# A change to a kernel

A Trainium2 kernel in raw Bass for eight cores. Each change is traced through the code before it is run; then its result is given, and at the end why.

## The inputs

From the reference program:

~~~python
kernel_name = 'mk_seq_preln_d1_jaxref_4096_05d227'
def setup_inputs(seed: int = 0):
    np.random.seed(seed)
    _w = jnp.asarray
    def _L0_attn_setup():
        import jax, jax.numpy as jnp
        import numpy as np
        DIM = 4096
        N_HEADS = 32
        HEAD_DIM = DIM // N_HEADS
        key = jax.random.key(seed)
        k0, k1, k2, k3, k4 = jax.random.split(key, 5)
        B, T = (2, 2048)
        x = jax.random.normal(k0, (B, T, DIM), dtype=jnp.float32)
        s = 1.0 / np.sqrt(DIM)
        wq = jax.random.normal(k1, (DIM, DIM), dtype=jnp.float32) * s
        wk = jax.random.normal(k2, (DIM, HEAD_DIM), dtype=jnp.float32) * s
        wv = jax.random.normal(k3, (DIM, HEAD_DIM), dtype=jnp.float32) * s
        wo = jax.random.normal(k4, (DIM, DIM), dtype=jnp.float32) * s
        return {'x': x, 'wq': wq, 'wk': wk, 'wv': wv, 'wo': wo}
    _L0_attn_in = _L0_attn_setup()
    def _L0_ffn_setup():
        import jax, jax.numpy as jnp
        import numpy as np
        B, S, D, O, E, R = (2, 4096, 4096, 4096, 8, 16)
        TOP_K = 2
        SCALING = 32.0 / 16.0
        key = jax.random.key(seed)
        k = jax.random.split(key, 6)
        x = jax.random.normal(k[0], (B, S, D), dtype=jnp.float32)
        W_base = jax.random.normal(k[1], (O, D), dtype=jnp.float32) * 0.02
        b_base = jax.random.normal(k[2], (O,), dtype=jnp.float32) * 0.02
        W_router = jax.random.normal(k[3], (E, D), dtype=jnp.float32) * 0.01
        lora_A = jax.random.normal(k[4], (E, R, D), dtype=jnp.float32) * (1.0 / np.sqrt(D))
        lora_B = jax.random.normal(k[5], (E, O, R), dtype=jnp.float32) * 0.02
        return {'x': x, 'W_base': W_base, 'b_base': b_base, 'W_router': W_router, 'lora_A': lora_A, 'lora_B': lora_B}
    _L0_ffn_in = _L0_ffn_setup()
    _d = {
        "L0_attn_x": _L0_attn_in["x"],
        "L0_attn_wq": _L0_attn_in["wq"],
        "L0_attn_wk": _L0_attn_in["wk"],
        "L0_attn_wv": _L0_attn_in["wv"],
        "L0_attn_wo": _L0_attn_in["wo"],
        "L0_ffn_W_base": _L0_ffn_in["W_base"],
        "L0_ffn_b_base": _L0_ffn_in["b_base"],
        "L0_ffn_W_router": _L0_ffn_in["W_router"],
        "L0_ffn_lora_A": _L0_ffn_in["lora_A"],
        "L0_ffn_lora_B": _L0_ffn_in["lora_B"],
    }
    _x0 = _d["L0_attn_x"]
    _d["L0_attn_x"] = jax.random.normal(jax.random.fold_in(jax.random.key(seed), 1), (1, 8192, 4096), dtype=_x0.dtype)
    del _x0
    return _d
~~~

## The kernel

This version passes the check below. Parts that the changes do not touch are left out, as marked.

~~~python
import contextlib
import numpy as np
import ml_dtypes
import concourse.bass as bass
import concourse.mybir as mybir
from concourse.bass_utils import run_bass_kernel_spmd
from concourse.alu_op_type import AluOpType as OP
F32 = mybir.dt.float32
BF16 = mybir.dt.bfloat16
AF = mybir.ActivationFunctionType
bf = ml_dtypes.bfloat16
D = 4096
T = 8192
NCHUNK = 32
NGROUP = 16
NEARLY = 8
NENT = 64
SCALE = 1.0 / float(np.sqrt(128.0))
SHIFT = -10.0
MASKED = -30000.0
NU = 8
EPS = 1e-5
NB = 4
NL = 5
LOW, HIGH = range(0, 4), range(4, 8)
UNITS = ([(s, tt) for s in range(6) for tt in range(8)]
# ... lines 27 to 29 left out
UNIT_OF = {u: n for n, u in enumerate(UNITS)}
FINAL_UNIT = [max(n for n, u in enumerate(UNITS) if u[0] == s) for s in range(16)]
QUARTER_UNIT = [UNIT_OF[(7, 3)] - 1 + (10 * k) // 16 for k in range(16)] + [
    UNIT_OF[(8, 0)] + (3 * k) // 4 for k in range(16)]
QUARTERS_AT = {n: [k for k in range(32) if QUARTER_UNIT[k] == n] for n in QUARTER_UNIT}
ROUTER_AT = {QUARTER_UNIT[4 * tt + 3] + 1: tt for tt in range(8)}
EXPERT_AT = {QUARTER_UNIT[4 * tt + 3] + 2: tt for tt in range(8)}
def n_batches(e):
    return e // 2 + 1
FIRST_BATCH = [sum(n_batches(x) for x in range(e)) for e in range(NENT + 1)]
NBATCH = FIRST_BATCH[NENT]
BATCHES = [(e, [j for j in (2 * b, 2 * b + 1) if j <= e]) for e in range(NENT) for b in range(n_batches(e))]
POS = [sum(2 * ((n_batches(x) + 1) // 2) for x in range(e)) + i for e in range(NENT) for i in range(n_batches(e))]
AT_POS = {p: b for b, p in enumerate(POS)}
def before_in_slot(b):
    p = POS[b] - NU
    while p >= 0 and p not in AT_POS:
        p -= NU
    return AT_POS.get(p)
def sums_of(e):
    n, first = (e + 1) // 4, FIRST_BATCH[e]
    parts = max(1, (n + 3) // 4)
    out = []
    for i in range(parts):
        size = n // parts + (i < n % parts)
        rest = (e + 1) % 4 if i == parts - 1 else 0
        out.append((e, first, size, rest >= 2, rest % 2 == 1))
        first += 2 * size
    return out
SUMS = [x for e in range(NENT) for x in sums_of(e)]
SUMS_BY = [sum(1 for x in SUMS if x[0] < e) for e in range(NENT + 1)]
def last_batch(k):
    e, first, size, pair, single = SUMS[k]
    return first + 2 * size + pair + single - 1
STEPS = [(k, i) for k in range(len(SUMS)) for i in range(1, max(SUMS[k][2], 1) + 1)]
def is_end(n):
    k, i = STEPS[n]
    return i == max(SUMS[k][2], 1)
END_STEP = {STEPS[n][0]: n for n in range(len(STEPS)) if is_end(n)}
STEP_OF = {}
# ... lines 70 to 74 left out
def sum_ticks():
    add, den, inv = [], [], []
    for n, (k, i) in enumerate(STEPS):
        e, first = SUMS[k][0], SUMS[k][1]
        if not is_end(n):
            add.append(first + 2 * i + 1)
            continue
        slack = 5 if e >= 12 else 3
        a = max(last_batch(k), den[k - NRED] if k >= NRED else 0)
        add.append(a)
        d = max(a + slack, den[-1] + 1 if k else 0)
        if k == SUMS_BY[e] and e >= 1:
            d = max(d, inv[e - 1][0] + (3 if e >= 12 else 1))
        den.append(d)
        if k == SUMS_BY[e + 1] - 1:
            inv.append((d, d + 1) if e >= 12 else (d, d))
            assert e + 2 >= NENT or inv[e][1] <= FIRST_BATCH[e + 2] + 1
    for b in range(NBATCH):
        old = before_in_slot(b)
        assert old is None or add[STEP_OF[old]] < b
    assert add == sorted(add)
    return add, den, inv
NRED = 4
ADD_TICK, DEN_TICK, INV_TICK = sum_ticks()
WINDOW = 117
WINDOW_0 = 12
SQUARES_AT = {1 + 4 * part: part for part in range(8)}
STAT_AT = {4 + 4 * part: part for part in range(8)}
STAT_COPY_AT, MEAN_AT, MEAN_COPY_AT, MEAN_SQUARE_AT, VARIANCE_AT = 33, 35, 36, 38, 40
KEY_AT = {43 + c: c for c in range(NCHUNK)}
INVERSE_AT, SCALED_MEAN_AT, KEYS_AT = 44, 47, 75
VALUE_AT = {77 + c: c for c in range(NCHUNK)}
VALUES_AT, TRANSPOSES_AT, VALUE_COPY_AT = 109, 112, 113
def late_tick(tick):
    return NEARLY + (tick - WINDOW_0) // WINDOW, (tick - WINDOW_0) % WINDOW
HALVES = [(0, 0), (1, 0), (0, 1), (1, 1)] + [(ot, hh) for ot in range(2, 32) for hh in range(2)]
LAST_HALF = {ot: i for i, (ot, hh) in enumerate(HALVES)}
EARLY_QUARTER = {2 + (29 * j) // 16: j for j in range(4 * NEARLY)}
# ... lines 113 to 124 left out
def build_nc():
    nc = bass.Bass("TRN2", target_bir_lowering=False)
    xown = nc.dram_tensor("xown", [1024, D], F32, kind="ExternalInput").ap()
    xt = nc.dram_tensor("xt", [NGROUP, 128, NCHUNK * 512], F32, kind="ExternalInput").ap()
    wqh = nc.dram_tensor("wqh", [32, 128, D], F32, kind="ExternalInput").ap()
    wkvh = nc.dram_tensor("wkvh", [128, NCHUNK * 256], F32, kind="ExternalInput").ap()
    woh = nc.dram_tensor("woh", [8, 128, NCHUNK * 512], F32, kind="ExternalInput").ap()
    wbh = nc.dram_tensor("wbh", [8, 128, NCHUNK * 512], F32, kind="ExternalInput").ap()
    bbase = nc.dram_tensor("bbase", [1, D], F32, kind="ExternalInput").ap()
    wra_in = nc.dram_tensor("wra", [128, NCHUNK * 136], F32, kind="ExternalInput").ap()
    bflat = nc.dram_tensor("bflat", [128, D], F32, kind="ExternalInput").ap()
    ident_in = nc.dram_tensor("identc", [128, 128], BF16, kind="ExternalInput").ap()
    diag_in = nc.dram_tensor("diagc", [128, 512], BF16, kind="ExternalInput").ap()
    pad_in = nc.dram_tensor("padc", [128, 512], BF16, kind="ExternalInput").ap()
    sel_in = nc.dram_tensor("selc", [128, 256], F32, kind="ExternalInput").ap()
    out_d = nc.dram_tensor("out", [1024, D], F32, kind="ExternalOutput").ap()
    x2scr = nc.dram_tensor("x2scr", [1024, D], F32).ap()
    held = contextlib.ExitStack()
    def left(stack, name, shape, dtype):
        return stack.enter_context(nc.sbuf_tensor(name, shape, dtype, side="left"))
    def right(stack, name, shape, dtype):
        return stack.enter_context(nc.sbuf_tensor(name, shape, dtype, side="right"))
    with held:
# ... lines 148 to 151 left out
        ones = left(held, "ones", [128, 128], BF16)
        eps_t = left(held, "epst", [128, 1], F32)
        shift = left(held, "shift", [128, 1], F32)
# ... lines 155 to 162 left out
        KV = left(held, "KV", [128, 16384], BF16)
# ... lines 164 to 176 left out
        p3 = contextlib.ExitStack()
        uring = right(p3, "uring", [128, NU * 1024], BF16)
        red = [right(p3, f"red{i}", [128, 512], BF16) for i in range(NRED)]
        sinv = right(p3, "sinv", [128, 512], F32)
        inv16 = right(p3, "inv16", [128, 16], F32)
        p3.close()
        pk.close()
        p4 = contextlib.ExitStack()
# ... lines 185 to 219 left out
        def wkv_early(c, v):
            base = 4096 if c < 16 else 12288 - 4096
            return KV[:, base + c * 256 + v * 128:base + c * 256 + (v + 1) * 128]
        def wkv_late(c, v):
            return xnT[:, 24576 + c * 256 + v * 128:24576 + c * 256 + (v + 1) * 128]
        def key_tile(j):
            return KV[:, j * 128:(j + 1) * 128]
        def value_tile(j):
            return KV[:, 8192 + j * 128:8192 + (j + 1) * 128]
        def u_t(b, n, at=0):
            s = (POS[b] % NU) * 1024 + at * 512
            return uring[:, s:s + n * 512]
        big = [held.enter_context(nc.psum_tensor(f"big{i}", [128, 1024], F32)) for i in range(2)]
        bank = [held.enter_context(nc.psum_tensor(f"bank{i}", [128, 512], F32)) for i in range(4)]
        qps = [big[0][:, 0:512], big[0][:, 512:1024]]
        kps = [big[1][:, 0:512], big[1][:, 512:1024]]
        vps = [bank[0][:], bank[1][:]]
        ppv = vps
        den = bank[2][:]
        kvb = bank[3][:]
        ptx = [p[:].bitcast(BF16) for p in bank]
        yps = [big[0][:, 0:512], big[0][:, 512:1024], big[1][:, 0:512], big[1][:, 512:1024]]
        ptq = [bank[0][:].bitcast(BF16), bank[1][:].bitcast(BF16)]
        pr = bank[2][:, 0:136]
        pth = bank[3][:, 0:64].bitcast(BF16)
        def stat_bank(g):
            return den if g < NEARLY else kvb
        def k_bank(g):
            return kps[g % 2] if g < NEARLY else kvb
        def v_bank(g):
            return vps[g % 2] if g < NEARLY else kvb
# ... lines 251 to 254 left out
        def sem(name):
            return semstack.enter_context(nc.semaphore(f"sem_{name}"))
        with semstack:
# ... lines 258 to 270 left out
            d_mm, d_var, a_lnk, a_rsk, d_mr = (sem(n) for n in ("d_mm", "d_var", "a_lnk", "a_rsk", "d_mr"))
            p_k, d_kr, d_k, p_v, d_vr, d_v, p_vt, a_vt = (
                sem(n) for n in ("p_k", "d_kr", "d_k", "p_v", "d_vr", "d_v", "p_vt", "a_vt"))
            p_sc, a_exp, p_pv, d_t, d_red, p_den, d_rec, d_ri, d_rb, d_raw = (
                sem(n) for n in ("p_sc", "a_exp", "p_pv", "d_t", "d_red", "p_den", "d_rec", "d_ri", "d_rb", "d_raw"))
            c_w = [sem(f"c_w{i}") for i in range(3)]
            c_res = [sem(f"c_res{i}") for i in range(2)]
            c_sum = [sem(f"c_sum{i}") for i in range(2)]
# ... lines 279 to 286 left out
            def after_setup(e):
                e.wait_ge(c_setup, 16)
                e.wait_ge(g_const, 4)
            def after_attention(e):
                e.wait_ge(p_pv, NBATCH)
                e.wait_ge(p_den, len(SUMS))
                e.wait_ge(d_raw, NENT)
                e.wait_ge(a_vt, NGROUP)
            def stored(e, s, tt):
                n = UNIT_OF[(s, tt)]
                e.wait_ge(c_sum[n % 2], 16 * (n // 2 + 1))
            def pe(t):
                after_setup(t)
                def own_quarter(n):
                    tt, q = n // 4, n % 4
                    if q == 0:
                        t.wait_ge(a_ap, tt + 1)
                    if n >= 4:
                        e, m = (a_te, d_te)[n % 2], n // 2 - 1
                        t.wait_ge(e, m)
                    for c in range(8):
                        ins = t.transpose(ptx[n % 4][:, c * 128:(c + 1) * 128],
                                          xnb[tt % 2][:, (8 * q + c) * 128:(8 * q + c + 1) * 128], ident[:])
                    ins.then_inc(p_tx, 1)
                def weight_sums():
                    t.wait_ge(c_wkv, 32)
                    for v in range(2):
                        for c in range(NCHUNK):
                            ins = t.matmul(kvb[:, v:v + 1], wkv_early(c, v), ones[:, 0:1],
                                           start=(c == 0), stop=(c == NCHUNK - 1))
                    ins.then_inc(p_S, 1)
                def stat_part(g, part, xs):
                    t.wait_ge(d_sq, 8 * (g - NEARLY) + part + 1)
# ... lines 320 to 345 left out
                def mean_square(g):
                    if g >= NEARLY:
                        t.wait_ge(a_mu, g + 1)
                        t.matmul(stat_bank(g), sel[:, 128:256], kA[:], start=True, stop=True).then_inc(p_ex, 1)
                        return
                    t.wait_ge(d_as, 32 * (g + 1))
                    if g >= 1:
                        t.wait_ge(d_var, g)
                    t.matmul(stat_bank(g), mean_w, kC[:], start=True, stop=True).then_inc(p_ex, 1)
                def value_transposes(g):
                    t.wait_ge(d_v, g + 1)
                    for i in range(4):
                        ins = t.transpose(kvb.bitcast(BF16)[:, i * 128:(i + 1) * 128],
                                          vT[:, i * 128:(i + 1) * 128], ident[:])
                    ins.then_inc(p_vt, 1)
# ... lines 361 to 413 left out
                def late_part(tick):
                    g, o = late_tick(tick)
                    if not NEARLY <= g < NGROUP:
                        return
                    if o in STAT_AT:
                        part = STAT_AT[o]
                        jq = 4 * (g - NEARLY) + part // 2
                        t.wait_ge(c_xl[jq % NL], 16 * (jq // NL + 1))
                        if part == 0:
                            t.wait_ge(a_vt, g)
                        stat_part(g, part, xl[jq % NL])
                    if o == MEAN_AT:
                        mean(g)
                    if o == MEAN_SQUARE_AT:
                        mean_square(g)
                    if o in KEY_AT:
                        c = KEY_AT[o]
                        if c == 0:
                            t.wait_ge(c_wkvl, 16)
                            t.wait_ge(d_var, g + 1)
                        jq = 4 * (g - NEARLY) + c // 8
                        ins = t.matmul(kvb, wkv_late(c, 0), xl[jq % NL][:, (c % 8) * 512:(c % 8 + 1) * 512],
                                       start=(c == 0), stop=(c == NCHUNK - 1))
                        if c == NCHUNK - 1:
                            ins.then_inc(p_k, 1)
                    if o in VALUE_AT:
                        c = VALUE_AT[o]
                        if c == 0:
                            t.wait_ge(d_kr, g + 1)
                        jq = 4 * (g - NEARLY) + c // 8
                        ins = t.matmul(kvb, wkv_late(c, 1), xl[jq % NL][:, (c % 8) * 512:(c % 8 + 1) * 512],
                                       start=(c == 0), stop=(c == NCHUNK - 1))
                        if c % 8 == 7:
                            ins.then_inc(p_vq, 1)
                    if o == TRANSPOSES_AT:
                        value_transposes(g)
                def scores(b):
                    e, tiles = BATCHES[b]
                    if b == 0:
                        t.wait_ge(a_q, 64)
                        t.wait_ge(c_mask, 32)
                    if b == 1:
                        t.wait_ge(d_k, NEARLY)
                    if b >= 2:
                        t.wait_ge(a_exp, b - 1)
                    if e % 4 == 0 and e in tiles:
                        t.wait_ge(d_k, e // 4 + 1)
                        t.wait_ge(a_vt, e // 4 + 1)
                    for i, j in enumerate(tiles):
                        to = big[b % 2][:, i * 512:(i + 1) * 512]
                        masks = [m for m, on in ((padneg, j == 0), (diagneg, j == e)) if on]
                        ins = t.matmul(to, key_tile(j), qr[:, 4096 + e * 512:4096 + (e + 1) * 512],
                                       start=True, stop=not masks)
                        for m in masks:
                            ins = t.matmul(to, ident[:], m[:], start=False, stop=m is masks[-1])
                    ins.then_inc(p_sc, 1)
                def weighted(b):
                    e, tiles = BATCHES[b]
                    t.wait_ge(a_exp, b + 1)
                    if b == FIRST_BATCH[e] and e >= 2:
                        t.wait_ge(d_raw, e - 1)
                    if b == 0:
                        t.wait_ge(d_v, NEARLY)
                    for i, j in enumerate(tiles):
                        ins = t.matmul(ppv[e % 2], value_tile(j), u_t(b, 1, i),
                                       start=(j == 0), stop=(j == e))
                    ins.then_inc(p_pv, 1)
                def denominators(k):
                    e = SUMS[k][0]
                    t.wait_ge(d_red, END_STEP[k] + 1)
                    if k == SUMS_BY[e] and e >= 1:
                        t.wait_ge(d_rec, e)
                    if k == 0:
                        t.wait_ge(d_var, NEARLY)
                    t.matmul(den, ones[:], red[k % NRED][:], start=(k == SUMS_BY[e]),
                             stop=(k == SUMS_BY[e + 1] - 1)).then_inc(p_den, 1)
                done = 0
                for b in range(NBATCH + 4):
                    if b < NBATCH:
                        scores(b)
                    if 2 <= b < NBATCH + 2:
                        weighted(b - 2)
                    while done < len(SUMS) and DEN_TICK[done] <= b:
                        denominators(done)
                        done += 1
                    if b < NBATCH:
                        late_part(b)
                while done < len(SUMS):
                    denominators(done)
                    done += 1
                def quarter(n):
                    t.wait_ge(a_ap2, n + 1)
                    if n >= 2:
                        t.wait_ge(d_te2, n - 1)
                    for c in range(8):
                        ins = t.transpose(ptq[n % 2][:, c * 128:(c + 1) * 128],
                                          xn2q[n % 2][:, c * 128:(c + 1) * 128], ident[:])
                    ins.then_inc(p_tx2, 1)
                def router(tt):
                    if tt == 0:
                        t.wait_ge(c_wra, 16)
                    t.wait_ge(d_te2, 4 * tt + 4)
                    if tt >= 1:
                        t.wait_ge(a_lgx, tt)
                        t.wait_ge(d_hw, tt)
                    for c in range(NCHUNK):
                        ins = t.matmul(pr, raw3[:, tt, c * 128:(c + 1) * 128], wra3[:, c, :],
                                       start=(c == 0), stop=(c == NCHUNK - 1))
                    ins.then_inc(p_r, 1)
                def expert_transpose(tt):
                    t.wait_ge(d_hw, tt + 1)
                    if tt >= 1:
                        t.wait_ge(a_ht, tt)
                    t.transpose(pth, hw[:], ident[:]).then_inc(p_ht, 1)
                t.wait_ge(a_exp, NBATCH)
                for n, (s, tt) in enumerate(UNITS):
                    for k in QUARTERS_AT.get(n, ()):
                        quarter(k)
                    if n in ROUTER_AT:
                        router(ROUTER_AT[n])
# ... lines 534 to 536 left out
                    if s == 0:
                        t.wait_ge(d_raw, 8 * tt + 8)
                    if n >= NB:
                        t.wait_ge(d_y, n - NB + 1)
# ... lines 541 to 544 left out
                    if s >= 8:
# ... lines 546 to 548 left out
                        ins = t.matmul(yps[n % NB], h_wT[:, tt * 128:(tt + 1) * 128],
                                       bbf[:, (s - 8) * 512:(s - 7) * 512], start=False, stop=True)
                    ins.then_inc(p_y, 1)
            def act(s):
                after_setup(s)
# ... lines 554 to 568 left out
                def own_copy(n):
                    tt, q = n // 4, n % 4
                    s.wait_ge(p_tx, n + 1)
                    s.copy(xnT3[:, 8 * q:8 * q + 8, tt * 128:(tt + 1) * 128],
                           ptx[n % 4].rearrange("p (c n) -> p c n", c=8)).then_inc(a_te, 1)
                def copy_query(hid):
                    ot, hh = HALVES[hid]
                    s.wait_ge(p_q, hid + 1)
                    s.copy(qr[:, 4096 + hh * 16384:4096 + (hh + 1) * 16384].rearrange(
                               "p (k h r) -> p k h r", k=32, h=32)[:, :, ot, :],
                           qps[hid % 2].rearrange("p (k r) -> p k r", k=32)).then_inc(a_q, 1)
                def early_squares(j, r):
                    if r == 0:
                        s.wait_ge(c_xe[j % 2], 16 * (j // 2 + 1))
                    if 8 * j + r >= 1:
                        s.wait_ge(d_as, 8 * j + r)
                    s.activation(sqf, xe[j % 2][:, r * 512:(r + 1) * 512], AF.Square,
                                 bias=0.0, scale=1.0).then_inc(a_sqf, 1)
                def copy_stats(g):
                    s.wait_ge(p_st, g - NEARLY + 1)
                    s.wait_ge(d_v, g)
                    s.copy(kA[:], stat_bank(g)).then_inc(a_st, 1)
                def copy_mean(g):
                    s.wait_ge(p_mu, g + 1)
                    s.copy(kB[:], kvb).then_inc(a_mu, 1)
                def inverse_std(g):
                    s.wait_ge(d_var, g + 1)
                    s.activation(kC[:], kC[:], AF.Ln, bias=eps_t[:], scale=1.0).then_inc(a_lnk, 1)
                    s.wait_ge(a_lnk, g + 1)
                    s.activation(kC[:], kC[:], AF.Exp, bias=0.0, scale=-0.5).then_inc(a_rsk, 1)
                def copy_values(g):
                    s.wait_ge(p_vt, g + 1)
                    s.copy(KV[:, 8192 + g * 512:8192 + (g + 1) * 512],
                           kvb.bitcast(BF16)[:, 0:512]).then_inc(a_vt, 1)
# ... lines 603 to 630 left out
                def exponentials(b):
                    e, tiles = BATCHES[b]
                    n = len(tiles) * 512
                    s.wait_ge(p_sc, b + 1)
                    old = before_in_slot(b)
                    if old is not None:
                        s.wait_ge(p_pv, old + 1)
                        s.wait_ge(d_red, STEP_OF[old] + 1)
                    s.activation(u_t(b, len(tiles)), big[b % 2][:, 0:n], AF.Exp, bias=shift[:],
                                 scale=SCALE).then_inc(a_exp, 1)
                def late_part(tick):
                    g, o = late_tick(tick)
                    if not NEARLY <= g < NGROUP:
                        return
                    if o == STAT_COPY_AT:
                        copy_stats(g)
                    if o == MEAN_COPY_AT:
                        copy_mean(g)
                    if o == INVERSE_AT:
                        inverse_std(g)
                    if o == VALUE_COPY_AT:
                        copy_values(g)
# ... lines 653 to 655 left out
                def load_quarter(n):
                    tt, q = n // 4, n % 4
                    stored(s, 2 * q, tt)
                    stored(s, 2 * q + 1, tt)
                    if n >= 2:
                        s.wait_ge(a_ap2, n - 1)
                    s.dma_start(x2q[n % 2][:],
                                x2scr[tt * 128:(tt + 1) * 128, q * 1024:(q + 1) * 1024]).then_inc(
                        c_x2q[n % 2], 16)
                def norm2(tt):
                    s.wait_ge(d_nm2, tt + 1)
                    s.activation(lnv2[:, tt:tt + 1], mv2[:, 2 * tt + 1:2 * tt + 2], AF.Ln,
                                 bias=eps_t[:], scale=1.0).then_inc(a_ln2, 1)
                    s.wait_ge(a_ln2, tt + 1)
                    s.activation(rstd2[:, tt:tt + 1], lnv2[:, tt:tt + 1], AF.Exp, bias=0.0,
                                 scale=-0.5).then_inc(a_rs2, 1)
                    s.wait_ge(a_rs2, tt + 1)
                    s.activation(negmur2[:, tt:tt + 1], negmu2[:, tt:tt + 1], AF.Identity, bias=0.0,
                                 scale=rstd2[:, tt:tt + 1]).then_inc(a_nr2, 1)
                def apply_quarter(n):
                    tt = n // 4
                    if n % 4 == 0:
                        norm2(tt)
                        s.wait_ge(a_nr2, tt + 1)
                    s.wait_ge(c_x2q[n % 2], 16 * (n // 2 + 1))
                    if n >= 2:
                        s.wait_ge(p_tx2, n - 1)
                    s.activation(xn2q[n % 2][:], x2q[n % 2][:], AF.Identity,
                                 bias=negmur2[:, tt:tt + 1], scale=rstd2[:, tt:tt + 1]).then_inc(a_ap2, 1)
                def logits(tt):
                    s.wait_ge(p_r, tt + 1)
                    if tt >= 1:
                        s.wait_ge(d_rt, 11 * tt)
                    s.copy(lg[:], pr[:, 0:8]).then_inc(a_lgx, 1)
                    s.wait_ge(d_rt, 11 * tt + 7)
                    s.activation(ee[:], lg[:], AF.Exp, bias=negm1[:], scale=1.0).then_inc(a_ee, 1)
                def copy_expert(tt):
                    s.wait_ge(p_ht, tt + 1)
                    s.copy(h_wT[:, tt * 128:(tt + 1) * 128], pth).then_inc(a_ht, 1)
# ... lines 695 to 707 left out
            def dve(v):
# ... lines 709 to 721 left out
                def own_copy(n):
                    tt, q = n // 4, n % 4
                    v.wait_ge(p_tx, n + 1)
                    v.tensor_copy(xnT3[:, 8 * q:8 * q + 8, tt * 128:(tt + 1) * 128],
                                  ptx[n % 4].rearrange("p (c n) -> p c n", c=8)).then_inc(d_te, 1)
# ... lines 727 to 747 left out
                def squares(g, part, xs):
                    if 8 * (g - NEARLY) + part >= 1:
                        v.wait_ge(p_sq, 8 * (g - NEARLY) + part)
                    x = xs[:, (part % 2) * 2048:(part % 2 + 1) * 2048]
                    v.tensor_tensor(sq, x, x, OP.mult).then_inc(d_sq, 1)
                def variance(g):
                    v.wait_ge(a_mu, g + 1)
                    v.wait_ge(p_ex, g + 1)
                    v.tensor_tensor(kC[:], kB[:], kB[:], OP.mult).then_inc(d_mm, 1)
                    v.wait_ge(d_mm, g + 1)
                    v.tensor_tensor(kC[:], stat_bank(g), kC[:], OP.subtract).then_inc(d_var, 1)
                def scaled_mean(g):
                    v.wait_ge(a_rsk, g + 1)
                    v.tensor_tensor(kB[:], kB[:], kC[:], OP.mult).then_inc(d_mr, 1)
                def keys(g):
                    v.wait_ge(p_k, g + 1)
                    v.wait_ge(d_mr, g + 1)
                    v.tensor_tensor(kA[:], k_bank(g), kC[:], OP.mult).then_inc(d_kr, 1)
                    v.wait_ge(d_kr, g + 1)
                    v.scalar_tensor_tensor(KV[:, g * 512:(g + 1) * 512], kB[:], negS[:, 0:1], kA[:],
                                           OP.mult, OP.add).then_inc(d_k, 1)
                def values(g):
                    if g < NEARLY:
                        v.wait_ge(p_v, g + 1)
                    else:
                        v.wait_ge(p_vq, 4 * (g - NEARLY) + 4)
                    v.wait_ge(d_k, g + 1)
                    v.tensor_tensor(kA[:], v_bank(g), kC[:], OP.mult).then_inc(d_vr, 1)
                    v.wait_ge(d_vr, g + 1)
                    if g >= 1:
                        v.wait_ge(p_vt, g)
                    v.scalar_tensor_tensor(vT[:], kB[:], negS[:, 1:2], kA[:],
                                           OP.mult, OP.add).then_inc(d_v, 1)
# ... lines 781 to 803 left out
                def add_quad(n):
                    k, i = STEPS[n]
                    first = SUMS[k][1]
                    v.wait_ge(a_exp, first + 2 * i + 2)
                    if n >= 1:
                        v.wait_ge(d_red, n)
                    x = u_t(first, 4) if i == 1 else tsum
                    v.tensor_tensor(tsum, x, u_t(first + 2 * i, 4), OP.add).then_inc(d_red, 1)
                def end_sum(n):
                    nonlocal folds
                    k = STEPS[n][0]
                    e, first, size, pair, single = SUMS[k]
                    rest = first + 2 * size
                    v.wait_ge(a_exp, last_batch(k) + 1)
                    if n >= 1:
                        v.wait_ge(d_red, n)
                    if k >= NRED:
                        v.wait_ge(p_den, k - NRED + 1)
                    to = red[k % NRED][:]
                    half = tsum[:, 0:1024] if size else u_t(rest, 2)
                    if size:
                        x = tsum if size >= 2 else u_t(first, 4)
                        v.tensor_tensor(half, x[:, 0:1024], x[:, 1024:2048], OP.add).then_inc(d_t, 1)
                        folds += 1
                        v.wait_ge(d_t, folds)
                    if size and pair:
                        v.tensor_tensor(half, half, u_t(rest, 2), OP.add).then_inc(d_t, 1)
                        folds += 1
                        v.wait_ge(d_t, folds)
                    if not size and not pair:
                        v.tensor_copy(to, u_t(rest, 1)).then_inc(d_red, 1)
                    elif not single:
                        v.tensor_tensor(to, half[:, 0:512], half[:, 512:1024], OP.add).then_inc(d_red, 1)
                    else:
                        v.tensor_tensor(to, half[:, 0:512], half[:, 512:1024], OP.add).then_inc(d_t, 1)
                        folds += 1
                        v.wait_ge(d_t, folds)
                        v.tensor_tensor(to, to, u_t(rest + pair, 1), OP.add).then_inc(d_red, 1)
                def invert(e):
                    v.wait_ge(p_den, SUMS_BY[e + 1])
                    if e >= 1:
                        v.wait_ge(d_raw, e)
                    v.transpose(sinv[:], den).then_inc(d_rec, 1)
                    v.wait_ge(d_rec, e + 1)
                    v.reciprocal(inv16[:].unsqueeze(2),
                                 sinv[:].rearrange("p (b j) -> p b j", b=16)[:, :, 0:1]).then_inc(d_ri, 1)
                def normalise(e):
                    tt, k8 = e // 8, e % 8
                    v.wait_ge(d_ri, e + 1)
                    v.transpose(sinv[:].rearrange("p (b j) -> p b j", b=16),
                                inv16[:].unsqueeze(2).to_broadcast([128, 16, 32])).then_inc(d_rb, 1)
                    v.wait_ge(d_rb, e + 1)
                    v.wait_ge(p_pv, FIRST_BATCH[e + 1])
                    v.tensor_tensor(raw3[:, tt, :].rearrange("p (h k r) -> p h k r", h=32, k=8)[:, :, k8, :],
                                    ppv[e % 2].rearrange("p (h r) -> p h r", h=32),
                                    sinv[:].rearrange("p (h r) -> p h r", h=32),
                                    OP.mult).then_inc(d_raw, 1)
                def late_part(tick):
                    g, o = late_tick(tick)
                    if not NEARLY <= g < NGROUP:
                        return
                    if o in SQUARES_AT:
                        part = SQUARES_AT[o]
                        jq = 4 * (g - NEARLY) + part // 2
                        v.wait_ge(c_xl[jq % NL], 16 * (jq // NL + 1))
                        squares(g, part, xl[jq % NL])
                    if o == VARIANCE_AT:
                        variance(g)
                    if o == SCALED_MEAN_AT:
                        scaled_mean(g)
                    if o == KEYS_AT:
                        keys(g)
                    if o == VALUES_AT:
                        values(g)
                steps_done, inverted, normalised = 0, 0, 0
                for b in range(INV_TICK[-1][1] + 1):
                    if b < NBATCH:
                        late_part(b)
                    while normalised < NENT and INV_TICK[normalised][0] <= b:
                        if inverted == normalised:
                            invert(inverted)
                            inverted += 1
                        if INV_TICK[normalised][1] > b:
                            break
                        normalise(normalised)
                        normalised += 1
                    while steps_done < len(STEPS) and ADD_TICK[steps_done] <= b:
                        if is_end(steps_done):
                            end_sum(steps_done)
                        else:
                            add_quad(steps_done)
                        steps_done += 1
                assert steps_done == len(STEPS) and normalised == NENT
                def copy_quarter(n):
                    tt, q = n // 4, n % 4
                    v.wait_ge(p_tx2, n + 1)
                    if q == 0:
                        v.wait_ge(p_y, UNIT_OF[(7, tt)] + 1)
                    v.tensor_copy(qr[:, tt * 4096 + q * 1024:tt * 4096 + (q + 1) * 1024],
                                  ptq[n % 2]).then_inc(d_te2, 1)
                def route(tt):
                    r0 = 11 * tt
# ... lines 906 to 909 left out
                    v.wait_ge(d_rt, r0 + 1)
                    v.tensor_scalar(negm1[:], m1[:], -1.0, None, OP.mult).then_inc(d_rt, 1)
                    v.wait_ge(d_rt, r0 + 2)
                    v.tensor_scalar(mask1[:], lg[:], m1[:], None, OP.is_equal).then_inc(d_rt, 1)
                    v.wait_ge(d_rt, r0 + 3)
                    v.scalar_tensor_tensor(lg2[:], mask1[:], -1e30, lg[:], OP.mult,
# ... lines 916 to 918 left out
                    v.wait_ge(d_rt, r0 + 5)
                    v.tensor_scalar(mask2[:], lg2[:], m2[:], None, OP.is_equal).then_inc(d_rt, 1)
                    v.wait_ge(d_rt, r0 + 6)
                    v.tensor_add(sel2[:], mask1[:], mask2[:]).then_inc(d_rt, 1)
# ... lines 923 to 976 left out
                def load_kv_weights():
                    for h in range(2):
                        g.dma_start(KV[:, 4096 + h * 8192:8192 + h * 8192],
                                    wkvh[:, h * 4096:(h + 1) * 4096]).then_inc(c_wkv, 16)
                def load_wq(ot):
                    if ot >= 2:
                        g.wait_ge(p_q, LAST_HALF[ot - 2] + 1)
                    g.dma_start(wq[ot % 2][:], wqh[ot]).then_inc(c_wq[ot % 2], 16)
                def load_early(j):
                    if j >= 2:
                        old = j - 2
                        if old % 4 == 3:
                            g.wait_ge(p_v, old // 4 + 1)
                        else:
                            g.wait_ge(p_eq, 3 * (old // 4) + old % 4 + 1)
                        g.wait_ge(a_sqf, 8 * old + 8)
                        g.wait_ge(d_ax, 8 * old + 8)
                    g.dma_start(xe[j % 2], xt[j // 4][:, (j % 4) * 4096:(j % 4 + 1) * 4096]).then_inc(
                        c_xe[j % 2], 16)
                def load_late(jq):
                    if jq >= NL:
                        g.wait_ge(p_vq, jq - NL + 1)
                    g.dma_start(xl[jq % NL],
                                xt[NEARLY + jq // 4][:, (jq % 4) * 4096:(jq % 4 + 1) * 4096]).then_inc(
                        c_xl[jq % NL], 16)
                def load_slice(n):
                    src = woh if n < 8 else wbh
                    for p in range(8):
                        g.dma_start(ws[n % 3][:, p * 2048:(p + 1) * 2048],
                                    src[n % 8][:, p * 2048:(p + 1) * 2048]).then_inc(c_w[n % 3], 16)
                def load_bias(n):
                    g.dma_start(biasb[n % 3][:],
                                bbase[0:1, (n - 8) * 512:(n - 7) * 512].partition_broadcast(128)).then_inc(
                        c_bias[n % 3], 16)
# ... lines 1011 to 1054 left out
                def load_residual(n):
                    s_, tt = UNITS[n]
                    if n >= 2:
                        s.wait_ge(d_y, n - 1)
                    if s_ < 8:
                        src = xown[tt * 128:(tt + 1) * 128, s_ * 512:(s_ + 1) * 512]
                    else:
                        stored(s, s_ - 8, tt)
                        src = x2scr[tt * 128:(tt + 1) * 128, (s_ - 8) * 512:(s_ - 7) * 512]
                    s.dma_start(xres[n % 2][:], src).then_inc(c_res[n % 2], 16)
# ... lines 1065 to 1083 left out
                def _(t):
                    pe(t)
                @block.scalar
                def _(s):
                    act(s)
                @block.vector
                def _(v):
                    dve(v)
                @block.gpsimd
                def _(g):
                    pool(g)
                @block.sync
                def _(s):
                    sp(s)
    return nc
_NC_CACHE = []
# ... lines 1100 to 1112 left out
    def slices(w, width):
        n = w.shape[1] // width
        return np.ascontiguousarray(
            w.reshape(NCHUNK, 128, n, width).transpose(2, 1, 0, 3).reshape(n, 128, NCHUNK * width))
# ... lines 1117 to 1153 left out
~~~

## The check

Each version is built for the chip and then run in the instruction-level simulator with its race detector on. The run must end, and the outputs must be finite and agree with the reference within bounds. A version can fail by a data race, a semaphore race, a deadlock, NaN or inf, wrong values, a read of memory that it has not written, or a refusal by the build. The simulator fills memory that was never written with NaN and refuses most reads of bytes that still belong to an earlier tile.

## Change 1, to the kernel above

~~~diff
--- before.py
+++ after.py
@@ -79,16 +79,12 @@
         if not is_end(n):
             add.append(first + 2 * i + 1)
             continue
-        slack = 5 if e >= 12 else 3
-        a = max(last_batch(k), den[k - NRED] if k >= NRED else 0)
+        a = max(last_batch(k), den[SUMS[k - NRED][0]] if k >= NRED else 0)
         add.append(a)
-        d = max(a + slack, den[-1] + 1 if k else 0)
-        if k == SUMS_BY[e] and e >= 1:
-            d = max(d, inv[e - 1][0] + (3 if e >= 12 else 1))
-        den.append(d)
         if k == SUMS_BY[e + 1] - 1:
+            d = max(a + (5 if e >= 12 else 3), den[-1] + 1 if e else 0)
+            den.append(d)
             inv.append((d, d + 1) if e >= 12 else (d, d))
-            assert e + 2 >= NENT or inv[e][1] <= FIRST_BATCH[e + 2] + 1
     for b in range(NBATCH):
         old = before_in_slot(b)
         assert old is None or add[STEP_OF[old]] < b
@@ -96,6 +92,32 @@
     return add, den, inv
 NRED = 4
 ADD_TICK, DEN_TICK, INV_TICK = sum_ticks()
+def weighted_ticks():
+    pv, copy = [], []
+    for b, (e, tiles) in enumerate(BATCHES):
+        t = b + 2
+        if b == FIRST_BATCH[e] and e >= 1:
+            t = max(t, copy[e - 1] + 2)
+        pv.append(max(t, pv[-1] if b else 0))
+        if b + 1 == FIRST_BATCH[e + 1]:
+            copy.append(max(pv[b], INV_TICK[e - 1][1] if e else 0))
+    assert all(pv[b] <= b + NU - 2 for b in range(NBATCH))
+    return pv, copy
+PV_TICK, COPY_TICK = weighted_ticks()
+LAST_TICK = max(PV_TICK[-1], INV_TICK[-1][1], COPY_TICK[-1])
+NBUF = 3
+def buffer_uses():
+    uses = []
+    for tick in range(LAST_TICK + 1):
+        if tick < NBATCH:
+            uses.append(("scores", tick))
+        uses += [("den", e) for e in range(NENT - 1) if DEN_TICK[e] == tick]
+    buf = {u: n % NBUF for n, u in enumerate(uses)}
+    before = {u: uses[n - NBUF] for n, u in enumerate(uses) if n >= NBUF}
+    buf["den", NENT - 1] = 2
+    before["den", NENT - 1] = [u for u in uses if buf[u] == 2][-1]
+    return buf, before
+BUF, BEFORE = buffer_uses()
 WINDOW = 117
 WINDOW_0 = 12
 SQUARES_AT = {1 + 4 * part: part for part in range(8)}
@@ -178,6 +200,7 @@
         uring = right(p3, "uring", [128, NU * 1024], BF16)
         red = [right(p3, f"red{i}", [128, 512], BF16) for i in range(NRED)]
         sinv = right(p3, "sinv", [128, 512], F32)
+        praw = right(p3, "praw", [128, 512], F32)
         inv16 = right(p3, "inv16", [128, 16], F32)
         p3.close()
         pk.close()
@@ -229,21 +252,21 @@
         def u_t(b, n, at=0):
             s = (POS[b] % NU) * 1024 + at * 512
             return uring[:, s:s + n * 512]
-        big = [held.enter_context(nc.psum_tensor(f"big{i}", [128, 1024], F32)) for i in range(2)]
-        bank = [held.enter_context(nc.psum_tensor(f"bank{i}", [128, 512], F32)) for i in range(4)]
+        big = [held.enter_context(nc.psum_tensor(f"big{i}", [128, 1024], F32)) for i in range(3)]
+        bank = [held.enter_context(nc.psum_tensor(f"bank{i}", [128, 512], F32)) for i in range(2)]
         qps = [big[0][:, 0:512], big[0][:, 512:1024]]
         kps = [big[1][:, 0:512], big[1][:, 512:1024]]
-        vps = [bank[0][:], bank[1][:]]
-        ppv = vps
-        den = bank[2][:]
-        kvb = bank[3][:]
-        ptx = [p[:].bitcast(BF16) for p in bank]
+        vps = [big[2][:, 0:512], big[2][:, 512:1024]]
+        ppv = bank[0][:]
+        esb = bank[0][:]
+        kvb = bank[1][:]
+        ptx = [p.bitcast(BF16) for p in (vps[0], vps[1], bank[0][:], bank[1][:])]
         yps = [big[0][:, 0:512], big[0][:, 512:1024], big[1][:, 0:512], big[1][:, 512:1024]]
-        ptq = [bank[0][:].bitcast(BF16), bank[1][:].bitcast(BF16)]
-        pr = bank[2][:, 0:136]
-        pth = bank[3][:, 0:64].bitcast(BF16)
+        ptq = [vps[0].bitcast(BF16), vps[1].bitcast(BF16)]
+        pr = bank[0][:, 0:136]
+        pth = bank[1][:, 0:64].bitcast(BF16)
         def stat_bank(g):
-            return den if g < NEARLY else kvb
+            return esb if g < NEARLY else kvb
         def k_bank(g):
             return kps[g % 2] if g < NEARLY else kvb
         def v_bank(g):
@@ -271,8 +294,8 @@
             d_mm, d_var, a_lnk, a_rsk, d_mr = (sem(n) for n in ("d_mm", "d_var", "a_lnk", "a_rsk", "d_mr"))
             p_k, d_kr, d_k, p_v, d_vr, d_v, p_vt, a_vt = (
                 sem(n) for n in ("p_k", "d_kr", "d_k", "p_v", "d_vr", "d_v", "p_vt", "a_vt"))
-            p_sc, a_exp, p_pv, d_t, d_red, p_den, d_rec, d_ri, d_rb, d_raw = (
-                sem(n) for n in ("p_sc", "a_exp", "p_pv", "d_t", "d_red", "p_den", "d_rec", "d_ri", "d_rb", "d_raw"))
+            p_sc, a_exp, p_pv, d_pv, d_t, d_red, p_den, d_rec, d_ri, d_rb, d_raw = (
+                sem(n) for n in ("p_sc", "a_exp", "p_pv", "d_pv", "d_t", "d_red", "p_den", "d_rec", "d_ri", "d_rb", "d_raw"))
             c_w = [sem(f"c_w{i}") for i in range(3)]
             c_res = [sem(f"c_res{i}") for i in range(2)]
             c_sum = [sem(f"c_sum{i}") for i in range(2)]
@@ -289,7 +312,7 @@
                 e.wait_ge(g_const, 4)
             def after_attention(e):
                 e.wait_ge(p_pv, NBATCH)
-                e.wait_ge(p_den, len(SUMS))
+                e.wait_ge(p_den, NENT)
                 e.wait_ge(d_raw, NENT)
                 e.wait_ge(a_vt, NGROUP)
             def stored(e, s, tt):
@@ -447,6 +470,14 @@
                             ins.then_inc(p_vq, 1)
                     if o == TRANSPOSES_AT:
                         value_transposes(g)
+                def free_buffer(what, n):
+                    old = BEFORE.get((what, n))
+                    if old is None:
+                        return
+                    if old[0] == "scores":
+                        t.wait_ge(a_exp, old[1] + 1)
+                    else:
+                        t.wait_ge(d_rec, old[1] + 1)
                 def scores(b):
                     e, tiles = BATCHES[b]
                     if b == 0:
@@ -454,13 +485,14 @@
                         t.wait_ge(c_mask, 32)
                     if b == 1:
                         t.wait_ge(d_k, NEARLY)
-                    if b >= 2:
-                        t.wait_ge(a_exp, b - 1)
+                    if b == 2:
+                        t.wait_ge(d_v, NEARLY)
+                    free_buffer("scores", b)
                     if e % 4 == 0 and e in tiles:
                         t.wait_ge(d_k, e // 4 + 1)
                         t.wait_ge(a_vt, e // 4 + 1)
                     for i, j in enumerate(tiles):
-                        to = big[b % 2][:, i * 512:(i + 1) * 512]
+                        to = big[BUF["scores", b]][:, i * 512:(i + 1) * 512]
                         masks = [m for m, on in ((padneg, j == 0), (diagneg, j == e)) if on]
                         ins = t.matmul(to, key_tile(j), qr[:, 4096 + e * 512:4096 + (e + 1) * 512],
                                        start=True, stop=not masks)
@@ -470,37 +502,34 @@
                 def weighted(b):
                     e, tiles = BATCHES[b]
                     t.wait_ge(a_exp, b + 1)
-                    if b == FIRST_BATCH[e] and e >= 2:
-                        t.wait_ge(d_raw, e - 1)
+                    if b == FIRST_BATCH[e] and e >= 1:
+                        t.wait_ge(d_pv, e)
                     if b == 0:
                         t.wait_ge(d_v, NEARLY)
                     for i, j in enumerate(tiles):
-                        ins = t.matmul(ppv[e % 2], value_tile(j), u_t(b, 1, i),
+                        ins = t.matmul(ppv, value_tile(j), u_t(b, 1, i),
                                        start=(j == 0), stop=(j == e))
                     ins.then_inc(p_pv, 1)
-                def denominators(k):
-                    e = SUMS[k][0]
-                    t.wait_ge(d_red, END_STEP[k] + 1)
-                    if k == SUMS_BY[e] and e >= 1:
-                        t.wait_ge(d_rec, e)
-                    if k == 0:
-                        t.wait_ge(d_var, NEARLY)
-                    t.matmul(den, ones[:], red[k % NRED][:], start=(k == SUMS_BY[e]),
-                             stop=(k == SUMS_BY[e + 1] - 1)).then_inc(p_den, 1)
-                done = 0
-                for b in range(NBATCH + 4):
+                def denominators(e):
+                    t.wait_ge(d_red, END_STEP[SUMS_BY[e + 1] - 1] + 1)
+                    free_buffer("den", e)
+                    for k in range(SUMS_BY[e], SUMS_BY[e + 1]):
+                        ins = t.matmul(big[BUF["den", e]][:, 0:512], ones[:], red[k % NRED][:],
+                                       start=(k == SUMS_BY[e]), stop=(k == SUMS_BY[e + 1] - 1))
+                    ins.then_inc(p_den, 1)
+                weighed, done = 0, 0
+                for b in range(LAST_TICK + 1):
                     if b < NBATCH:
                         scores(b)
-                    if 2 <= b < NBATCH + 2:
-                        weighted(b - 2)
-                    while done < len(SUMS) and DEN_TICK[done] <= b:
+                    while weighed < NBATCH and PV_TICK[weighed] <= b:
+                        weighted(weighed)
+                        weighed += 1
+                    while done < NENT - 1 and DEN_TICK[done] <= b:
                         denominators(done)
                         done += 1
                     if b < NBATCH:
                         late_part(b)
-                while done < len(SUMS):
-                    denominators(done)
-                    done += 1
+                assert weighed == NBATCH and done == NENT - 1
                 def quarter(n):
                     t.wait_ge(a_ap2, n + 1)
                     if n >= 2:
@@ -527,6 +556,8 @@
                     t.transpose(pth, hw[:], ident[:]).then_inc(p_ht, 1)
                 t.wait_ge(a_exp, NBATCH)
                 for n, (s, tt) in enumerate(UNITS):
+                    if n == 1:
+                        denominators(NENT - 1)
                     for k in QUARTERS_AT.get(n, ()):
                         quarter(k)
                     if n in ROUTER_AT:
@@ -636,7 +667,7 @@
                     if old is not None:
                         s.wait_ge(p_pv, old + 1)
                         s.wait_ge(d_red, STEP_OF[old] + 1)
-                    s.activation(u_t(b, len(tiles)), big[b % 2][:, 0:n], AF.Exp, bias=shift[:],
+                    s.activation(u_t(b, len(tiles)), big[BUF["scores", b]][:, 0:n], AF.Exp, bias=shift[:],
                                  scale=SCALE).then_inc(a_exp, 1)
                 def late_part(tick):
                     g, o = late_tick(tick)
@@ -818,7 +849,7 @@
                     if n >= 1:
                         v.wait_ge(d_red, n)
                     if k >= NRED:
-                        v.wait_ge(p_den, k - NRED + 1)
+                        v.wait_ge(p_den, SUMS[k - NRED][0] + 1)
                     to = red[k % NRED][:]
                     half = tsum[:, 0:1024] if size else u_t(rest, 2)
                     if size:
@@ -839,11 +870,16 @@
                         folds += 1
                         v.wait_ge(d_t, folds)
                         v.tensor_tensor(to, to, u_t(rest + pair, 1), OP.add).then_inc(d_red, 1)
-                def invert(e):
-                    v.wait_ge(p_den, SUMS_BY[e + 1])
+                def copy_weighted(e):
+                    v.wait_ge(p_pv, FIRST_BATCH[e + 1])
                     if e >= 1:
                         v.wait_ge(d_raw, e)
-                    v.transpose(sinv[:], den).then_inc(d_rec, 1)
+                    v.tensor_copy(praw[:], ppv).then_inc(d_pv, 1)
+                def invert(e):
+                    v.wait_ge(p_den, e + 1)
+                    if e >= 1:
+                        v.wait_ge(d_raw, e)
+                    v.transpose(sinv[:], big[BUF["den", e]][:, 0:512]).then_inc(d_rec, 1)
                     v.wait_ge(d_rec, e + 1)
                     v.reciprocal(inv16[:].unsqueeze(2),
                                  sinv[:].rearrange("p (b j) -> p b j", b=16)[:, :, 0:1]).then_inc(d_ri, 1)
@@ -853,9 +889,9 @@
                     v.transpose(sinv[:].rearrange("p (b j) -> p b j", b=16),
                                 inv16[:].unsqueeze(2).to_broadcast([128, 16, 32])).then_inc(d_rb, 1)
                     v.wait_ge(d_rb, e + 1)
-                    v.wait_ge(p_pv, FIRST_BATCH[e + 1])
+                    v.wait_ge(d_pv, e + 1)
                     v.tensor_tensor(raw3[:, tt, :].rearrange("p (h k r) -> p h k r", h=32, k=8)[:, :, k8, :],
-                                    ppv[e % 2].rearrange("p (h r) -> p h r", h=32),
+                                    praw[:].rearrange("p (h r) -> p h r", h=32),
                                     sinv[:].rearrange("p (h r) -> p h r", h=32),
                                     OP.mult).then_inc(d_raw, 1)
                 def late_part(tick):
@@ -875,8 +911,8 @@
                         keys(g)
                     if o == VALUES_AT:
                         values(g)
-                steps_done, inverted, normalised = 0, 0, 0
-                for b in range(INV_TICK[-1][1] + 1):
+                steps_done, inverted, normalised, copied = 0, 0, 0, 0
+                for b in range(LAST_TICK + 1):
                     if b < NBATCH:
                         late_part(b)
                     while normalised < NENT and INV_TICK[normalised][0] <= b:
@@ -887,13 +923,16 @@
                             break
                         normalise(normalised)
                         normalised += 1
+                    while copied < NENT and COPY_TICK[copied] <= b:
+                        copy_weighted(copied)
+                        copied += 1
                     while steps_done < len(STEPS) and ADD_TICK[steps_done] <= b:
                         if is_end(steps_done):
                             end_sum(steps_done)
                         else:
                             add_quad(steps_done)
                         steps_done += 1
-                assert steps_done == len(STEPS) and normalised == NENT
+                assert steps_done == len(STEPS) and normalised == NENT and copied == NENT
                 def copy_quarter(n):
                     tt, q = n // 4, n % 4
                     v.wait_ge(p_tx2, n + 1)
~~~

### Trace

**Step 1. The hunks in order.**
- `sum_ticks`: `DEN_TICK` becomes one entry per `e` instead of one per sum, and the slack and `inv` assertion go.
- `weighted_ticks`, `LAST_TICK`, `buffer_uses`: new schedules `PV_TICK`, `COPY_TICK`, `BUF`, `BEFORE`.
- `praw`: new SBUF tile, [128, 512] F32, 2 KiB per partition.
- PSUM: three `big` (two banks each) and two `bank`. `ppv`, `esb` and `pr` share `bank[0]`; `kvb` and `pth` are `bank[1]`; `vps` and `ptq` are the halves of `big[2]`.
- `d_pv`: new semaphore. `after_attention` now waits `p_den` 64.
- PE: `free_buffer`, `scores` on three buffers, `weighted` gated by `d_pv`, `denominators` per `e` into a `big` buffer, the last one at unit `n == 1`.
- ACT: `exponentials` reads `big[BUF["scores", b]]`.
- DVE: the `end_sum` wait on `p_den`; new `copy_weighted`; `invert` and `normalise` read new sources; the tick loop gains a copy loop.

**Step 2. Do the new tables build?** `FIRST_BATCH` begins 0, 1, 2, 4, 6, 9 and `NBATCH` is 1056. For e = 0 the only sum has `last_batch` 0, so a = 0 and d = max(0 + 3, 0) = 3, giving `inv[0] = (3, 3)`. For e = 1 `last_batch` is 1, so d = max(1 + 3, 3 + 1) = 4, giving `inv[1] = (4, 4)`. For e = 2 `last_batch` is 3, so d = 6; for e = 3 it is 5, so d = 8. At the end e = 62 gives a = 1023 and d = 1028, and e = 63 gives a = 1055 and `inv = (1060, 1061)`.

The index `den[SUMS[k - NRED][0]]` always names an earlier `e`, because no `e` has more than four sums, so the entry exists. The table builds.

**Step 3. `weighted_ticks` by hand.**
- b = 0: pv = 2, `copy[0] = max(2, 0) = 2`.
- b = 1 (e = 1, first batch): t = max(3, copy[0] + 2) = 4, so pv[1] = 4. Since b + 1 = FIRST_BATCH[2] = 2, `copy[1] = max(4, INV_TICK[0][1] = 3) = 4`.
- b = 2, 3 (e = 2): pv = 6, 6 and `copy[2] = 6`.
- b = 4, 5 (e = 3): pv = 8, 8 and `copy[3] = 8`.
- b = 6 to 8 (e = 4): pv = 10 and `copy[4] = 10`, with `INV_TICK[4]` at 11.

The assertion `pv[b] <= b + NU - 2` allows b + 6. The widest of these is 4 over (pv[2] = 6, pv[4] = 8, pv[6] = 10), so it holds here. Later entries have pv at the first batch about b + 3 and then b + 2, so nothing stops the import.

**Step 4. PSUM reuse at the start of attention.** Could scores overwrite live early data? Uses run scores 0, 1, 2 in buffers 0, 1, 2, then scores 3 in 0 and den 0 in 1. Buffer 2 aliases `vps`, which DVE `values` reads; `if b == 2: t.wait_ge(d_v, NEARLY)` closes that.

`weighted(0)` now writes the bank that held the early statistics. `t.wait_ge(d_v, NEARLY)` covers it, since `d_v` follows `d_k`, `d_mr`, `a_rsk` and so `d_var`. The removed `d_var` wait in `denominators` is thus replaced.

The PSUM total is 3 × 2 + 2 = 8 banks, exactly the eight the Trainium skill's PSUM page gives.

**Step 5. Rotation against PE order.** PE emits scores, then weighted, then denominators in each tick, and `uses` lists scores before den. `DEN_TICK` is strictly increasing, so list order equals issue order. den 0 in buffer 1 follows scores 1: `t.wait_ge(a_exp, 2)`. A score following a den waits `d_rec`, which `invert` raises on the transpose that reads the buffer. The reuse is ordered.

**Step 6. DVE emission order inside a tick.** Can `normalise(e)` be issued before the copy it needs? It contains `v.wait_ge(d_pv, e + 1)`, and only `copy_weighted(e)` raises `d_pv` to e + 1 (`v.tensor_copy(praw[:], ppv).then_inc(d_pv, 1)`), on the same DVE queue. The loop does, per tick, `late_part`, then the invert/normalise loop, then `while copied < NENT and COPY_TICK[copied] <= b`, then the sums. `normalise(e)` therefore needs `COPY_TICK[e]` strictly below `INV_TICK[e][1]`.

- e = 0: copy at tick 2, normalise at tick 3. It is issued in the right order and `d_pv` becomes 1.
- e = 1: copy at tick 4, `INV_TICK[1] = (4, 4)`. At b = 4 the test `INV_TICK[1][0] <= 4` is true, so `invert(1)` is emitted. `INV_TICK[1][1] > b` is 4 > 4, false, so there is no break and `normalise(1)` is emitted. Only after that does the copy loop emit `copy_weighted(1)`.

The order on the DVE queue is therefore: `invert(1)`; `normalise(1)` with its wait on `d_pv` 2; `copy_weighted(1)`, which would make `d_pv` 2. e = 2 (6 and 6) and e = 3 (8 and 8) tie in the same way; from e = 4 on the copy comes first.

**Step 7. Can anything else release it?** The Trainium skill's TensorE page describes VectorE as strict FIFO, so the copy cannot pass the waiting instruction. At that point `d_pv` is 1, from `copy_weighted(0)` alone.

The earlier waits are met: PE tick 4 issues `weighted(1)` (needs `d_pv` 1) and `denominators(1)`, so `invert(1)` completes with `p_den` 2. Then DVE's multiply in `normalise(1)` waits for `d_pv` 2 with no instruction ahead of it or on another engine that increments that semaphore.

PE reaches `weighted(2)`, whose `t.wait_ge(d_pv, 2)` also never passes, and ACT stops once its ring slots need `p_pv` and `d_red`. No timing changes this, because it is fixed by program order.

**Step 8. Remaining places.** `praw` is written by `copy_weighted` before `normalise` reads it, and is rewritten after `v.wait_ge(d_raw, e)`. `tensor_copy` from PSUM to fp32 SBUF on DVE is a legal move.

Final denominator: unit 0 writes `big[0]` after `t.wait_ge(a_exp, NBATCH)`. den 62 (tick 1028) was overwritten by a later score that waited its `d_rec`, so no reader is left there. Whether unit 0's weight load depends on `after_attention`, which now needs the den issued at `n == 1`, lies in left-out lines of `pool`.

`end_sum` waits `p_den` for the `e` of sum k − 4, which lets `red` be rewritten only after its matmul group.

**Step 9. Weighing.** Buffers, banks and sums hold up where printed. The order of normalise before copy at tick 4 is a wait on an instruction later in the same in-order queue, certain on every schedule and reached near the start of attention. The forecast is a hang: DVE stops in `normalise(1)` on `d_pv` and the other engines stop behind it.

Verdict before the run: it deadlocks (chance of passing: 4 in 100).

### Result

The version deadlocked.

~~~text
DeadlockException: Deadlock detected!
simulate(): machine quiescent with 5 timeline(s) still parked — deadlock:
  Core 0: DVE waits for an instruction of its own.
  Core 0: DVE is stuck at I-23491 (EventSemaphore, just before kernel.py:893): sem_d_pv (Sem161) is 1 and must be >= 2. DVE I-23495 (TensorCopy, kernel.py:877) would add 1, but comes 4 instructions after this wait, on the same engine; 62 more instructions would add to it.
  Core 0: PE is stuck at I-3271 (EventSemaphore, just before kernel.py:510): sem_d_pv (Sem161) is 1 and must be >= 2. DVE I-23495 (TensorCopy, kernel.py:877) would add 1, but comes 4 instructions after I-23491, where DVE is stuck; 62 more instructions would add to it.
  Core 0: PL is stuck at I-28122 (EventSemaphore, just before kernel.py:1038): sem_p_vq (Sem134) is 0 and must be >= 1. PE I-4035 (Matmult, kernel.py:467) would add 1, but comes 764 instructions after I-3271, where PE is stuck; 31 more instructions would add to it.
  Core 0: SP is stuck at I-28357 (EventSemaphore, just after kernel.py:1108): sem_p_pv (Sem160) is 2 and must be >= 1056. PE I-3273 (Matmult, kernel.py:510) would add 1, but comes 2 instructions after I-3271, where PE is stuck; 1053 more instructions would add to it.
  Core 0: ACT is stuck at I-17240 (EventSemaphore, just before kernel.py:670): sem_p_sc (Sem158) is 7 and must be >= 8. PE I-3281 (Matmult, kernel.py:497) would add 1, but comes 10 instructions after I-3271, where PE is stuck; 1048 more instructions would add to it.
~~~

## Trying a fix

Step 6 found this fault. DVE I-23491 is the wait of `normalise(1)` for `sem_d_pv` 2, and I-23495 is the `tensor_copy` of `copy_weighted(1)`, four instructions later. The repair must emit a tick's copies ahead of its `normalise` calls.

~~~diff
--- before.py
+++ after.py
@@ -916,4 +916,7 @@
                     if b < NBATCH:
                         late_part(b)
+                    while copied < NENT and COPY_TICK[copied] <= b:
+                        copy_weighted(copied)
+                        copied += 1
                     while normalised < NENT and INV_TICK[normalised][0] <= b:
                         if inverted == normalised:
@@ -924,7 +927,4 @@
                         normalise(normalised)
                         normalised += 1
-                    while copied < NENT and COPY_TICK[copied] <= b:
-                        copy_weighted(copied)
-                        copied += 1
                     while steps_done < len(STEPS) and ADD_TICK[steps_done] <= b:
                         if is_end(steps_done):
~~~

The ties at ticks 4, 6 and 8 now emit the copy first. The new risk is the opposite tie: `copy_weighted(e)` waits for `normalise(e - 1)`. The ticks exclude it: copies 1 to 4 at 4, 6, 8 and 10 follow normalisations at 3, 4, 6 and 8, and later gaps do not close. What remains is the last denominator at `n == 1`: a hang if unit 0's weights wait for `after_attention` in left-out lines, though they are likely loaded earlier. Chance of passing: 83 in 100.

The patched version passed the check.

The run confirms the forecast, on the simulator only; the patched version was not run on a chip. The patch cures the fault by emission order alone and keeps the change. At the tied ticks 4, 6 and 8 `invert` now comes behind the copy and its wait on `p_pv`. The forecast's "likely loaded earlier" guessed at left-out lines; the run ended with `denominators(NENT - 1)` still at `n == 1`.

## Why change 1 failed

The deciding rule is that a wait cannot be met by a later instruction of its own queue; it comes from the message. Before the change these lines were safe because `normalise` waited on `p_pv`, which PE raises, where it now waits on `d_pv`; its waits on `d_ri` and `d_rb` are met by DVE instructions that come ahead of them. The Trainium skill's TensorE page calls VectorE strict FIFO, so a chip would hang as well (not run).

The trace in hindsight. The forecast of the trace was right, and step 6 decided it. A statement of step 7 is false: "ACT stops once its ring slots need `p_pv` and `d_red`"; ACT stops at `sem_p_sc` 7, needing 8, because PE is held in `weighted(2)` of tick 6 after `scores(6)`. Step 1 is also loose where it says that the slack goes: only the name `slack` does, and its values 5 and 3 stay inline in `d`. The open doubt of step 8, whether the weight load waits on a denominator issued at `n == 1`, rested on left-out lines; the patched version keeps that order and ends. The tables of steps 2 and 3 recount correctly, and so do the ties of step 6, only at e = 1, 2 and 3.

To carry over. When a change inserts a step whose semaphore a later step of the same in-order queue waits on, and both are placed by computed ticks, compare the two ticks for every index and check which loop emits first on a tie.
